# A change to a kernel

A Trainium2 kernel in raw Bass. Each change is traced through the code before it is run; then its result is given, and at the end why.

## The inputs

The reference program's inputs, by name, type and shape:

~~~text
x: float32 [16, 128, 1024]
ctx_4096: float32 [16, 128, 1024]
L0_ffn_A: float32 [8, 16, 1024]
L0_ffn_B: float32 [8, 1024, 16]
L0_ffn_Wr: float32 [8, 1024]
L0_ffn_br: float32 [8]
~~~

## The kernel

This version passes the check below.

~~~python
from contextlib import ExitStack
import numpy as np
import concourse.bass as bass
from concourse import mybir
from concourse.alu_op_type import AluOpType as ALU
FP32 = mybir.dt.float32
FP32R = mybir.dt.float32r
ACT = mybir.ActivationFunctionType
AX = mybir.AxisListType
NSEQ, L, D = 16, 128, 1024
GW = 512
NT = GW // 128
NG = NSEQ * D // GW
HEADS, RANK = 8, 16
HR = HEADS * RANK
LOWN = HR + HEADS
DC = D // 128
GAIN = float(HEADS) * 32.0 / RANK
TOPK = int(2 * np.log(L))
EPS = 1e-5
NEG = -3.0e38
SLOTS = 4
FIRST = 7
LOOPS = 5
SETS = ["F", "G", "Gv", "D1", "D2", "D3", "D4", "C1", "C2", "I"]
PRODUCTS = ("D1", "D2", "D3", "D4")
NSPLIT = 2
def dft_matrices():
    n = np.arange(L)
    even = np.outer(np.arange(1, 64), n) * (2 * np.pi / L)
    odd = np.outer(2 * np.arange(64) + 1, n) * (np.pi / L)
    alt = (-1.0) ** n
    F = np.concatenate([np.ones((1, L)), np.cos(even), alt[None], -np.sin(even)])
    G = np.concatenate([np.cos(odd), -np.sin(odd)])
    Gv = G.copy()
    Gv[:, L - 1] -= G.sum(1)
    C1 = np.concatenate([np.ones((1, L)), 2 * np.cos(even), alt[None], 2 * np.cos(even)]) / L
    zero = np.zeros((1, L))
    C2 = np.concatenate([zero, 2 * np.sin(even), zero, -2 * np.sin(even)]) / L
    D1 = C1 / 2
    D2 = -C2 / 2
    D2[0] = 0.5
    D3 = np.concatenate([np.cos(odd), np.cos(odd)]) / L
    D4 = np.concatenate([-np.sin(odd), np.sin(odd)]) / L
    mats = dict(F=F.T, G=G.T, Gv=Gv.T, C1=C1, C2=C2, D1=D1, D2=D2, D3=D3, D4=D4, I=np.eye(L))
    return np.ascontiguousarray(np.concatenate([mats[k] for k in SETS], 1).astype(np.float32))
def build(nc, x, ctx, A, B, Wr, br, mats, out):
    es = ExitStack()
    with es:
        def sb(name, shape, dtype=FP32):
            return es.enter_context(nc.sbuf_tensor(name, shape, dtype))
        def ps(name, shape):
            return es.enter_context(nc.psum_tensor(name, shape, FP32))
        def sem(name):
            return es.enter_context(nc.semaphore(name))
        M_sb = sb("M_sb", [128, len(SETS) * L])
        M = {k: M_sb[:, i * L:(i + 1) * L] for i, k in enumerate(SETS)}
        SPLIT = SETS[:3 + NSPLIT]
        Mhl = [sb(f"M{p}", [128, len(SPLIT) * L], FP32R) for p in ("hi", "lo")]
        MS = {k: [m[:, i * L:(i + 1) * L] for m in Mhl] for i, k in enumerate(SPLIT)}
        X = sb("X", [128, NSEQ * D])
        CTX = [sb(f"CTX{i}", [128, D]) for i in range(2)]
        Chl = [[sb(f"C{p}{i}", [128, GW], FP32R) for p in ("hi", "lo")] for i in range(2)]
        q = sb("q", [128, GW])
        qhl = [sb(f"q{p}", [128, GW], FP32R) for p in ("hi", "lo")]
        K = [sb(f"K{i}", [128, GW]) for i in range(SLOTS)]
        Ks = [sb(f"Ks{i}", [128, GW]) for i in range(SLOTS)]
        V = [sb(f"V{i}", [128, GW]) for i in range(SLOTS)]
        Vs = [sb(f"Vs{i}", [128, GW]) for i in range(SLOTS)]
        QK = sb("QK", [128, 2, GW])
        top8 = sb("top8", [128, NT, 8])
        ninth = sb("ninth", [128, NT, 8])
        left1 = sb("left1", [128, NT, L])
        left2 = [sb(f"left2{i}", [128, NT, L]) for i in range(2)]
        E = [sb(f"E{i}", [128, NT, L]) for i in range(2)]
        dtop = sb("dtop", [128, NT, TOPK])
        etop = sb("etop", [128, NT, TOPK])
        stop = sb("stop", [128, NT])
        lnsum = sb("lnsum", [128, NT])
        shift = [sb(f"shift{i}", [128, NT]) for i in range(2)]
        WT = sb("WT", [128, GW])
        WThl = [sb(f"WT{p}", [128, GW], FP32R) for p in ("hi", "lo")]
        PW = sb("PW", [128, 4, GW])
        PWhl = [[sb(f"PW{p}{i}", [128, GW], FP32R) for p in ("hi", "lo")] for i in range(NSPLIT)]
        x2 = [sb(f"x2{i}", [128, D]) for i in range(2)]
        xT = [sb(f"xT{i}", [128, GW]) for i in range(2)]
        ABT = sb("ABT", [128, DC, LOWN])
        BT = sb("BT", [128, D])
        BThl = [sb(f"BT{p}", [128, D], FP32R) for p in ("hi", "lo")]
        pw = PW[:, :, :].rearrange("p (a b) c -> p a (b c)", a=2)
        A_sb, W_sb = pw[:, 0, :], pw[0:HEADS, 1, :]
        B_sb = x2[0][:, :].rearrange("p (h c r) -> p h c r", h=HEADS, r=RANK)
        B_by = x2[1][:, :].rearrange("p (c h r) -> p c h r", h=HEADS, r=RANK)
        br_sb = sb("br_sb", [128, HEADS])
        amean = sb("amean", [128, 2])
        consts = sb("consts", [128, 3])
        ast = sb("ast", [128, 2, 6])
        st1 = sb("st1", [128, 2, 6])
        mv1 = [sb(f"mv1{i}", [128, 2]) for i in range(2)]
        nm1 = sb("nm1", [128, 2])
        rs1 = [sb(f"rs1{i}", [128, 2]) for i in range(2)]
        st2 = sb("st2", [128, 2, 6])
        mv2 = sb("mv2", [128, 2])
        ve2 = sb("ve2", [128, 1])
        rs2 = sb("rs2", [128, 1])
        lraw = sb("lraw", [128, HEADS])
        lg = sb("lg", [128, HEADS])
        lmax = sb("lmax", [128, 1])
        le = sb("le", [128, HEADS])
        lsum = sb("lsum", [128, 1])
        lrec = sb("lrec", [128, 1])
        sc = sb("sc", [128, HEADS])
        z = sb("z", [128, HEADS, RANK])
        ffn = sb("ffn", [128, D])
        zThl = [sb(f"zT{p}", [128, 128], FP32R) for p in ("hi", "lo")]
        pKV = ps("pKV", [128, GW])
        pQ = ps("pQ", [128, GW])
        pC = ps("pC", [128, NT, L])
        pT = ps("pT", [128, GW])
        pWc = ps("pWc", [128, GW])
        pWn = ps("pWn", [128, GW])
        pO = ps("pO", [128, GW])
        pL = ps("pL", [128, GW])
        setup_banks = (pT, pO, pWc, pWn)
        pLow, pZ = pL[:, 0:LOWN], pL[:, 256:384]
        d_mat, d_AW, d_B = sem("d_mat"), sem("d_AW"), sem("d_B")
        d_x = [sem(f"d_x{i}") for i in range(2)]
        d_ctx = [sem(f"d_ctx{i}") for i in range(2)]
        d_ks = [sem(f"d_ks{i}") for i in range(SLOTS)]
        d_vs = [sem(f"d_vs{i}") for i in range(SLOTS)]
        d_out = sem("d_out")
        t_setup, t_K, t_Q, t_V, t_C, t_WT, t_Wc, t_Wn, t_O, t_XT, t_low, t_zT, t_F = (
            sem("t_" + n) for n in "setup K Q V C WT Wc Wn O XT low zT F".split())
        a_setup, a_q, a_K, a_V, a_etop, a_ln, a_E, a_left, a_F, a_PWhi, a_WT, a_WThi, a_Chi, a_XT, a_le, a_zT = (
            sem("a_" + n) for n in "setup q K V etop ln E left F PWhi WT WThi Chi XT le zT".split())
        v_setup, v_stat, v_stats, v_QK, v_top, v_left1, v_nine, v_left2, v_dtop, v_stop, v_shift0, v_shift = (
            sem("v_" + n) for n in "setup stat stats QK top left1 nine left2 dtop stop shift0 shift".split())
        v_PW, v_x2, v_st, v_mv2, v_lraw, v_lmax, v_lg, v_lrec, v_sc, v_z, v_zTlo, v_BT, v_Mhi, v_M, v_prep, v_init, v_apart = (
            sem("v_" + n) for n in "PW x2 st mv2 lraw lmax lg lrec sc z zTlo BT Mhi M prep init apart".split())
        g_B, g_PWlo, g_qlo, g_WTlo, g_out, g_setup, g_rsa, g_rs1, g_W, g_rsb, g_rs2 = (sem("g_" + n) for n in "B PWlo qlo WTlo out setup rsa rs1 W rsb rs2".split())
        c_Clo = sem("c_Clo")
        block = es.enter_context(nc.Block())
        class At:
            def __init__(self, j, off):
                self.j, self.off = j, off
                self.half = off % 2
                self.r2, self.r4 = off % 2, off % 4
                self.seq_r2 = off // 2 % 2
            def __sub__(self, lag):
                return At(self.j, self.off - lag)
            def exists(self):
                return not isinstance(self.j, int) or 0 <= SLOTS * self.j + self.off < NG
            def count(self, each=1, more=0):
                return self.j * (SLOTS * each) + ((self.off + 1) * each + more)
            def seqs(self, each=1, more=0):
                return self.j * (SLOTS // 2 * each) + ((self.off // 2 + 1) * each + more)
            def turns(self, each):
                return self.j * each + (self.off // SLOTS + 1) * each
            def seq(self):
                return self.j * (SLOTS // 2) + self.off // 2
            def col(self, half=0):
                return self.j * (SLOTS // 2 * D) + (self.off // 2 * D + half * GW)
        def wait(eng, semaphore, value):
            if not isinstance(value, int) or value > 0:
                eng.wait_ge(semaphore, value)
        def wait_apart(eng, semaphore, value):
            wait(eng, semaphore, value)
            if not isinstance(value, int):
                eng.sem_inc(v_apart, 1)
        def split_product(bank, left, right, start=True, stop=True):
            (lh, ll), (rh, rl) = left, right
            nc.tensor.matmul(bank, lh, rh, start=start, stop=False)
            nc.tensor.matmul(bank, lh, rl, start=False, stop=False)
            return nc.tensor.matmul(bank, ll, rh, start=False, stop=stop)
        def slots(eng, one_slot, setup={}):
            for s in range(-1, FIRST):
                if s in setup:
                    setup[s]()
                one_slot(At(0, s))
            with eng.Fori(0, LOOPS) as j:
                for k in range(SLOTS):
                    one_slot(At(j, FIRST + k))
            for s in range(FIRST, NG + 5 - SLOTS * LOOPS):
                one_slot(At(LOOPS, s))
        cols = [slice(h * GW, (h + 1) * GW) for h in range(2)]
        tiles = [slice(t * 128, (t + 1) * 128) for t in range(NT)]
        @block.sync
        def _(sp):
            sp.dma_start(X[:, 0:D], x[0]).then_inc(d_x[0], 16)
            sp.dma_start(M_sb[:, :], mats).then_inc(d_mat, 16)
            sp.dma_start(CTX[0][:, :], ctx[0]).then_inc(d_ctx[0], 16)
            sp.dma_start(A_sb, A.rearrange("h r d -> (h r) d")).then_inc(d_AW, 16)
            sp.dma_start(W_sb, Wr).then_inc(d_AW, 16)
            sp.dma_start(CTX[1][:, :], ctx[1]).then_inc(d_ctx[1], 16)
            sp.dma_start(br_sb[:, :], br.partition_broadcast(128)).then_inc(d_B, 16)
            sp.dma_start(B_sb.rearrange("p h c r -> p h (c r)"),
                         B.rearrange("h (p c) r -> p h (c r)", p=128)).then_inc(d_B, 16)
            sp.dma_start(X[:, D:2 * D], x[1]).then_inc(d_x[1], 16)
            sp.wait_ge(d_x[0], 16)
            sp.dma_start(X[:, 2 * D:3 * D], x[2]).then_inc(d_x[0], 16)
            def slot(s):
                nxt = s - (-6)
                if s.half == 1 and s.exists() and nxt.exists():
                    r = nxt.seq_r2
                    wait(sp, d_x[r], (s - (-2)).turns(16))
                    sp.dma_start(X[:, bass.ds(nxt.col(), D)],
                                 x[bass.ds(nxt.seq(), 1)].rearrange("a p d -> (a p) d")).then_inc(d_x[r], 16)
                if s.exists():
                    r = s.r4
                    wait(sp, a_K, s.count())
                    sp.dma_start(Ks[r][1:64, :], K[r][65:128, :]).then_inc(d_ks[r], 16)
                    sp.dma_start(Ks[r][64:128, :], K[r][0:64, :]).then_inc(d_ks[r], 16)
                    sp.dma_start(Ks[r][0:1, :], CTX[s.seq_r2][127:128, cols[s.half]]).then_inc(d_ks[r], 16)
                    wait(sp, a_V, s.count())
                    sp.dma_start(Vs[r][0:64, :], V[r][64:128, :]).then_inc(d_vs[r], 16)
                    sp.dma_start(Vs[r][64:128, :], V[r][0:64, :]).then_inc(d_vs[r], 16)
                nxt = s - (-4)
                if s.half == 1 and s.exists() and nxt.exists():
                    r = s.seq_r2
                    for g in (s - 1, s):
                        wait(sp, d_ks[g.r4], g.turns(48))
                    sp.dma_start(CTX[r][:, :],
                                 ctx[bass.ds(nxt.seq(), 1)].rearrange("a p d -> (a p) d")).then_inc(d_ctx[r], 16)
                f = s - 5
                if f.half == 1 and f.exists():
                    wait(sp, g_out, f.seqs(2))
                    sp.dma_start(out[bass.ds(f.seq(), 1)].rearrange("a p d -> (a p) d"),
                                 X[:, bass.ds(f.col(), D)]).then_inc(d_out, 16)
            slots(sp, slot)
            sp.wait_ge(d_out, 16 * NSEQ)
        @block.tensor
        def _(pe):
            mm = nc.tensor.matmul
            def weights_A():
                pe.wait_ge(v_setup, 1)
                for u in range(DC // 2):
                    for c in (2 * u, 2 * u + 1):
                        at, to = slice(c * 128, (c + 1) * 128), c % 2 * LOWN
                        nc.tensor.transpose(setup_banks[u][:, to:to + HR], A_sb[:, at], M["I"])
                        last = nc.tensor.transpose(setup_banks[u][:, to + HR:to + LOWN], W_sb[:, at],
                                                   M["I"][0:HEADS, 0:HEADS])
                    last.then_inc(t_setup, 1)
            def weights_B():
                pe.wait_ge(g_B, 1)
                pe.wait_ge(a_setup, DC // 2)
                for u in range(2):
                    for c in range(4):
                        last = nc.tensor.transpose(setup_banks[2 + u][:, tiles[c]],
                                                   B_by[:, 4 * u + c, :, :].rearrange("p h r -> p (h r)"), M["I"])
                    last.then_inc(t_setup, 1)
            def slot(s):
                c, g, h, e, f = s - 1, s - 2, s - 3, s - 4, s - 5
                if e.exists():
                    wait(pe, v_x2, e.count())
                    for t in range(NT):
                        at = e.half * GW + t * 128
                        last = nc.tensor.transpose(pO[:, tiles[t]], x2[e.seq_r2][:, at:at + 128], M["I"])
                    last.then_inc(t_XT, 1)
                if s.exists():
                    ctx_halves = [m[:, :] for m in Chl[s.r2]]
                    wait(pe, c_Clo, s.count())
                    wait(pe, a_V, s.count(1, -1))
                    split_product(pKV[:, :], MS["F"], ctx_halves).then_inc(t_K, 1)
                if c.exists():
                    wait(pe, v_QK, c.count(2))
                    wait(pe, a_E, c.count(2, -2))
                    for t in range(NT):
                        mm(pC[:, t, :], QK[:, 0, tiles[t]], M["C1"], start=True, stop=False)
                        last = mm(pC[:, t, :], QK[:, 1, tiles[t]], M["C2"], start=False, stop=True)
                    last.then_inc(t_C, 1)
                if g.exists():
                    wait(pe, g_W, g.count(2))
                    for t in range(NT):
                        last = nc.tensor.transpose(pT[:, tiles[t]], E[g.r2][:, t, :], M["I"])
                    last.then_inc(t_WT, 1)
                if e.exists():
                    wait(pe, a_XT, e.count())
                    if e.half == 0:
                        wait(pe, v_zTlo, e.seqs(1, -1))
                    for t in range(NT):
                        chunk = e.half * NT + t
                        last = mm(pLow, xT[e.r2][:, tiles[t]], ABT[:, chunk, :],
                                  start=(chunk == 0), stop=(chunk == DC - 1))
                    if e.half == 1:
                        last.then_inc(t_low, 1)
                if h.exists():
                    for p in range(NSPLIT, 4):
                        wait(pe, v_PW, h.count(4, p - 3))
                        mm(pO[:, :], M[PRODUCTS[p]], PW[:, p, :], start=(p == NSPLIT), stop=False)
                    for p in range(NSPLIT):
                        wait(pe, g_PWlo, h.count(NSPLIT, p + 1 - NSPLIT))
                        last = split_product(pO[:, :], MS[PRODUCTS[p]], [m[:, :] for m in PWhl[p]],
                                             start=(NSPLIT == 4 and p == 0), stop=(p == NSPLIT - 1))
                    last.then_inc(t_O, 1)
                if f.half == 1 and f.exists():
                    wait(pe, v_zTlo, f.seqs())
                    if h.exists():
                        wait(pe, v_PW, h.count(4))
                    for b, bank in enumerate((pWc, pWn)):
                        split_product(bank[:, :], [m[:, :] for m in zThl], [m[:, cols[b]] for m in BThl])\
                            .then_inc(t_F, 1)
                if s.exists():
                    wait(pe, g_qlo, s.count())
                    wait(pe, v_QK, s.count(2, -2))
                    split_product(pQ[:, :], MS["F"], [m[:, :] for m in qhl]).then_inc(t_Q, 1)
                    wait(pe, a_K, s.count())
                    split_product(pKV[:, :], MS["Gv"], ctx_halves).then_inc(t_V, 1)
                if g.exists():
                    w_halves = [m[:, :] for m in WThl]
                    wait(pe, g_WTlo, g.count())
                    if not h.exists():
                        wait(pe, a_setup, DC // 2 + 2)
                    if f.half == 1 and f.exists():
                        wait(pe, a_F, f.seqs(2, -1))
                    split_product(pWc[:, :], MS["F"], w_halves).then_inc(t_Wc, 1)
                    if f.half == 1 and f.exists():
                        wait(pe, a_F, f.seqs(2))
                    split_product(pWn[:, :], MS["G"], w_halves).then_inc(t_Wn, 1)
                if e.half == 1 and e.exists():
                    wait(pe, v_z, e.seqs())
                    nc.tensor.transpose(pZ, z[:, :, :].rearrange("p h r -> p (h r)"), M["I"]).then_inc(t_zT, 1)
            pe.wait_ge(d_mat, 16)
            pe.wait_ge(v_M, 1)
            slots(pe, slot, {1: weights_A, 2: weights_B, 3: lambda: pe.wait_ge(v_M, 2), 4: lambda: pe.wait_ge(v_BT, 2)})
        @block.scalar
        def _(act):
            act.preload_act_table_set("natural_log_exp_and_others")
            def weights_A():
                for u in range(DC // 2):
                    act.wait_ge(t_setup, u + 1)
                    act.copy(ABT[:, 2 * u:2 * u + 2, :],
                             setup_banks[u][:, 0:2 * LOWN].rearrange("p (c n) -> p c n", c=2)).then_inc(a_setup, 1)
            def weights_B():
                for u in range(2):
                    act.wait_ge(t_setup, DC // 2 + u + 1)
                    act.copy(BT[:, :].rearrange("k (p c) -> k c p", c=DC)[:, 4 * u:4 * u + 4, :],
                             setup_banks[2 + u][:, :].rearrange("k (c p) -> k c p", c=4)).then_inc(a_setup, 1)
            def leave(s):
                e, n = s - 4, s - (-1)
                if s.exists():
                    wait(act, t_V, s.count())
                    act.copy(V[s.r4][:, :], pKV[:, :]).then_inc(a_V, 1)
                if e.half == 1 and e.exists():
                    wait(act, t_zT, e.seqs())
                    act.copy(zThl[0][:, :], pZ).then_inc(a_zT, 1)
                if n.exists():
                    wait(act, g_rs1, n.seqs())
                    for to in (q, qhl[0]):
                        act.activation(to[:, :], X[:, bass.ds(n.col(n.half), GW)], ACT.Identity,
                                       bias=rs1[n.seq_r2][:, 1:2], scale=rs1[n.seq_r2][:, 0:1]).then_inc(a_q, 1)
            def slot(s):
                c, g, h, e, f, n = s - 1, s - 2, s - 3, s - 4, s - 5, s - (-1)
                if e.exists():
                    wait(act, t_XT, e.count())
                    act.copy(xT[e.r2][:, :], pO[:, :]).then_inc(a_XT, 1)
                if s.exists():
                    wait(act, t_K, s.count())
                    act.copy(K[s.r4][:, :], pKV[:, :]).then_inc(a_K, 1)
                if h.exists():
                    for p in range(NSPLIT):
                        wait(act, v_PW, h.count(4, p - 3))
                        act.copy(PWhl[p][0][:, :], PW[:, p, :]).then_inc(a_PWhi, 1)
                if n.exists():
                    if n.half == 0:
                        wait(act, d_ctx[n.seq_r2], n.turns(16))
                    act.copy(Chl[n.r2][0][:, :], CTX[n.seq_r2][:, cols[n.half]]).then_inc(a_Chi, 1)
                if g.exists():
                    wait(act, t_WT, g.count())
                    act.copy(WThl[0][:, :], pT[:, :]).then_inc(a_WThi, 1)
                    act.copy(WT[:, :], pT[:, :]).then_inc(a_WT, 1)
                early = c.exists() and not g.exists()
                if early:
                    leave(s)
                if c.exists():
                    wait(act, v_dtop, c.count())
                    act.activation(etop[:, :, :], dtop[:, :, :], ACT.Exp).then_inc(a_etop, 1)
                if c.exists():
                    wait(act, v_stop, c.count())
                    act.activation(lnsum[:, :], stop[:, :], ACT.Ln).then_inc(a_ln, 1)
                for u in range(2):
                    if c.exists():
                        wait(act, v_shift, c.count())
                        for t in (2 * u, 2 * u + 1):
                            last = act.activation(E[c.r2][:, t, :], pC[:, t, :], ACT.Exp,
                                                  bias=shift[c.r2][:, t:t + 1])
                        last.then_inc(a_E, 1)
                        for t in (2 * u, 2 * u + 1):
                            last = act.activation(left2[c.r2][:, t, :], left2[c.r2][:, t, :], ACT.Exp,
                                                  bias=shift[c.r2][:, t:t + 1])
                        last.then_inc(a_left, 1)
                    if u == 0 and e.half == 1 and e.exists():
                        wait(act, v_lg, e.seqs())
                        act.activation(le[:, :], lg[:, :], ACT.Exp, accum_out=lsum[:, :]).then_inc(a_le, 1)
                    if f.half == 1 and f.exists():
                        wait(act, g_out, f.seqs(2, u - 3))
                        wait(act, t_F, f.seqs(2, u - 1))
                        act.copy(ffn[:, cols[u]], (pWc, pWn)[u][:, :]).then_inc(a_F, 1)
                if not early:
                    leave(s)
            slots(act, slot, {1: weights_A, 2: weights_B})
        @block.gpsimd
        def _(pool):
            def rstd(n):
                mv, rs = mv1[n.seq_r2], rs1[n.seq_r2]
                wait(pool, v_stats, n.seqs())
                pool.tensor_tensor(nm1[:, 0:1], mv[:, 0:1], consts[:, 1:2], ALU.mult).then_inc(g_rsa, 1)
                pool.tensor_tensor(nm1[:, 1:2], mv[:, 1:2], consts[:, 2:3], ALU.add).then_inc(g_rsa, 1)
                wait(pool, g_rsa, n.seqs(3, -1))
                pool.tensor_tensor(rs[:, 0:1], nm1[:, 1:2], consts[:, 0:1], ALU.pow).then_inc(g_rsa, 1)
                wait(pool, g_rsa, n.seqs(3))
                pool.tensor_tensor(rs[:, 1:2], nm1[:, 0:1], rs[:, 0:1], ALU.mult).then_inc(g_rs1, 1)
            def slot(s):
                c, g, h, f, n = s - 1, s - 2, s - 3, s - 5, s - (-1)
                if h.exists():
                    for p in range(NSPLIT):
                        hi, lo = PWhl[p]
                        wait(pool, a_PWhi, h.count(NSPLIT, p + 1 - NSPLIT))
                        pool.tensor_tensor(lo[:, :], PW[:, p, :], hi[:, :].bitcast(FP32), ALU.subtract).then_inc(g_PWlo, 1)
                if s.exists():
                    hi, lo = qhl
                    wait(pool, a_q, s.count(2))
                    pool.tensor_tensor(lo[:, :], q[:, :], hi[:, :].bitcast(FP32), ALU.subtract).then_inc(g_qlo, 1)
                if s.exists() and n.exists():
                    hi, lo = Chl[n.r2]
                    wait(pool, a_Chi, n.count())
                    pool.tensor_tensor(lo[:, :], CTX[n.seq_r2][:, cols[n.half]], hi[:, :].bitcast(FP32),
                                       ALU.subtract).then_inc(c_Clo, 1)
                if g.exists():
                    hi, lo = WThl
                    wait(pool, a_WT, g.count())
                    pool.tensor_tensor(lo[:, :], WT[:, :], hi[:, :].bitcast(FP32),
                                       ALU.subtract).then_inc(g_WTlo, 1)
                if n.half == 0 and n.exists():
                    rstd(n)
                if c.exists():
                    for u in range(2):
                        at = slice(2 * u, 2 * u + 2)
                        wait(pool, a_left, c.count(2, u - 1))
                        pool.tensor_tensor(E[c.r2][:, at, :], E[c.r2][:, at, :], left2[c.r2][:, at, :],
                                           ALU.subtract).then_inc(g_W, 1)
                if h.half == 1 and h.exists():
                    wait(pool, v_mv2, h.seqs())
                    pool.tensor_tensor(ve2[:, :], mv2[:, 1:2], consts[:, 2:3], ALU.add).then_inc(g_rsb, 1)
                    wait(pool, g_rsb, h.seqs())
                    pool.tensor_tensor(rs2[:, :], ve2[:, :], consts[:, 0:1], ALU.pow).then_inc(g_rs2, 1)
                if f.half == 1 and f.exists():
                    for b in range(2):
                        wait(pool, a_F, f.seqs(2, b - 1))
                        pool.tensor_tensor(X[:, bass.ds(f.col(b), GW)], ffn[:, cols[b]],
                                           x2[f.seq_r2][:, cols[b]], ALU.add).then_inc(g_out, 1)
            for i, value in enumerate((-0.5, -1.0, EPS)):
                pool.memset(consts[:, i:i + 1], value).then_inc(g_setup, 1)
            pool.wait_ge(g_setup, 3)
            def weights():
                pool.wait_ge(d_B, 32)
                pool.tensor_copy(B_by.rearrange("p c h r -> p h c r"), B_sb).then_inc(g_B, 1)
            slots(pool, slot, {1: weights})
        @block.vector
        def _(dve):
            def weights():
                dve.wait_ge(d_AW, 32)
                done = 0
                for rows, m in ((HR, A_sb), (HEADS, W_sb)):
                    dve.bn_stats(ast[0:rows, 0, :], m[:, cols[0]]).then_inc(v_prep, 1)
                    dve.bn_stats(ast[0:rows, 1, :], m[:, cols[1]]).then_inc(v_prep, 1)
                    dve.wait_ge(v_prep, done + 2)
                    dve.bn_aggr(amean[0:rows, :], ast[0:rows, :, :]).then_inc(v_prep, 1)
                    dve.wait_ge(v_prep, done + 3)
                    dve.tensor_scalar(m[:, :], m[:, :], amean[0:rows, 0:1], None, ALU.subtract).then_inc(v_prep, 1)
                    done += 4
                    dve.wait_ge(v_prep, done)
                dve.memset(lmax[:, :], 0.0).then_inc(v_setup, 1)
            def split_matrices(first, last):
                at = slice(first * L, last * L)
                dve.tensor_copy(Mhl[0][:, at], M_sb[:, at]).then_inc(v_Mhi, 1)
                dve.wait_ge(v_Mhi, 1 if first == 0 else 2)
                dve.tensor_tensor(Mhl[1][:, at], M_sb[:, at], Mhl[0][:, at].bitcast(FP32), ALU.subtract).then_inc(v_M, 1)
            def first_slot():
                dve.wait_ge(d_mat, 16)
                split_matrices(0, 3)
                hi, lo = Chl[0]
                dve.wait_ge(a_Chi, 1)
                dve.tensor_tensor(lo[:, :], CTX[0][:, cols[0]], hi[:, :].bitcast(FP32), ALU.subtract).then_inc(c_Clo, 1)
                weights()
            def split_B():
                split_matrices(3, len(SPLIT))
                dve.wait_ge(a_setup, DC // 2 + 2)
                dve.tensor_copy(BThl[0][:, :], BT[:, :]).then_inc(v_BT, 1)
                dve.wait_ge(v_BT, 1)
                dve.tensor_tensor(BThl[1][:, :], BT[:, :], BThl[0][:, :].bitcast(FP32), ALU.subtract).then_inc(v_BT, 1)
            def statistics(n):
                wait(dve, d_x[n.seq_r2], n.turns(16))
                for b in range(2):
                    dve.bn_stats(st1[:, b, :], X[:, bass.ds(n.col(b), GW)]).then_inc(v_stat, 1)
                wait_apart(dve, v_stat, n.seqs(2))
                dve.bn_aggr(mv1[n.seq_r2][:, :], st1[:, :, :]).then_inc(v_stats, 1)
            def products(s):
                wait(dve, t_Q, s.count())
                wait(dve, a_K, s.count())
                dve.tensor_tensor(QK[:, 0, :], pQ[:, :], K[s.r4][:, :], ALU.mult).then_inc(v_QK, 1)
                wait(dve, d_ks[s.r4], s.turns(48))
                dve.tensor_tensor(QK[:, 1, :], pQ[:, :], Ks[s.r4][:, :], ALU.mult).then_inc(v_QK, 1)
            def slot(s):
                c, h, e, nxt = s - 1, s - 3, s - 4, s - (-2)
                ffn_here = e.half == 1 and e.exists()
                if h.exists():
                    r = h.r4
                    wait(dve, t_Wc, h.count())
                    dve.tensor_tensor(PW[:, 0, :], pWc[:, :], K[r][:, :], ALU.mult).then_inc(v_PW, 1)
                    dve.tensor_tensor(PW[:, 1, :], pWc[:, :], Ks[r][:, :], ALU.mult).then_inc(v_PW, 1)
                    wait(dve, t_Wn, h.count())
                    wait(dve, a_V, h.count())
                    dve.tensor_tensor(PW[:, 2, :], pWn[:, :], V[r][:, :], ALU.mult).then_inc(v_PW, 1)
                    wait(dve, d_vs[r], h.turns(32))
                    dve.tensor_tensor(PW[:, 3, :], pWn[:, :], Vs[r][:, :], ALU.mult).then_inc(v_PW, 1)
                early = c.exists() and not (s - 2).exists()
                if early:
                    products(s)
                if c.exists():
                    wait_apart(dve, t_C, c.count())
                    for t in range(NT):
                        dve.max(top8[:, t, :], pC[:, t, :]).then_inc(v_top, 1)
                    wait(dve, v_top, c.count(NT))
                    dve.tensor_tensor(dtop[:, :, 0:8], top8[:, :, :], top8[:, :, 0:1].broadcast_to([128, NT, 8]),
                                      ALU.subtract)
                    for t in range(NT):
                        dve.match_replace(left1[:, t, :], top8[:, t, :], pC[:, t, :], NEG).then_inc(v_left1, 1)
                    wait(dve, v_left1, c.count(NT))
                    dve.reduce_max(ninth[:, :, 0:1], left1[:, :, :], AX.X).then_inc(v_nine, 1)
                    wait(dve, v_nine, c.count())
                    dve.tensor_tensor(dtop[:, :, 8:9], ninth[:, :, 0:1], top8[:, :, 0:1],
                                      ALU.subtract).then_inc(v_dtop, 1)
                    for t in range(NT):
                        dve.match_replace(left2[c.r2][:, t, :], ninth[:, t, :], left1[:, t, :], NEG)\
                           .then_inc(v_left2, 1)
                    wait(dve, a_etop, c.count())
                    dve.reduce_sum(stop[:, :], etop[:, :, :], AX.X).then_inc(v_stop, 1)
                if ffn_here:
                    wait(dve, t_low, e.seqs())
                    wait(dve, g_rs2, e.seqs())
                    dve.scalar_tensor_tensor(lraw[:, :], pLow[:, HR:LOWN], rs2[:, :], br_sb[:, :],
                                             ALU.mult, ALU.add).then_inc(v_lraw, 1)
                if c.exists():
                    wait(dve, a_ln, c.count())
                    dve.scalar_tensor_tensor(shift[c.r2][:, :], top8[:, :, 0], -1.0, lnsum[:, :],
                                             ALU.mult, ALU.subtract).then_inc(v_shift, 1)
                if ffn_here:
                    wait(dve, v_lraw, e.seqs())
                    dve.reduce_max(lmax[:, :], lraw[:, :], AX.X).then_inc(v_lmax, 1)
                    wait(dve, v_lmax, e.seqs())
                    dve.tensor_scalar(lg[:, :], lraw[:, :], lmax[:, :], None, ALU.subtract).then_inc(v_lg, 1)
                if s.half == 0 and nxt.exists():
                    statistics(nxt)
                if h.exists():
                    mine = x2[h.seq_r2][:, cols[h.half]]
                    if h.half == 0:
                        wait(dve, g_out, h.seqs(2, -4))
                    wait(dve, t_O, h.count())
                    dve.tensor_tensor(mine, pO[:, :], X[:, bass.ds(h.col(h.half), GW)], ALU.add).then_inc(v_x2, 1)
                    wait(dve, v_x2, h.count())
                    dve.bn_stats(st2[:, h.half, :], mine).then_inc(v_st, 1)
                if ffn_here:
                    wait(dve, a_le, e.seqs())
                    dve.reciprocal(lrec[:, :], lsum[:, :]).then_inc(v_lrec, 1)
                    wait(dve, v_lrec, e.seqs())
                    dve.tensor_scalar(sc[:, :], le[:, :], lrec[:, :], GAIN, ALU.mult, ALU.mult).then_inc(v_sc, 1)
                    wait(dve, v_sc, e.seqs())
                    dve.scalar_tensor_tensor(z[:, :, :], pLow[:, 0:HR].rearrange("p (h r) -> p h r", h=HEADS), rs2[:, :],
                                             sc[:, :].rearrange("p (h a) -> p h a", a=1).broadcast_to([128, HEADS, RANK]),
                                             ALU.mult, ALU.mult).then_inc(v_z, 1)
                if s.exists() and not early:
                    products(s)
                if ffn_here:
                    wait(dve, a_zT, e.seqs())
                    dve.tensor_tensor(zThl[1][:, :], pZ, zThl[0][:, :].bitcast(FP32), ALU.subtract).then_inc(v_zTlo, 1)
                if h.half == 1 and h.exists():
                    wait_apart(dve, v_st, h.count())
                    dve.bn_aggr(mv2[:, :], st2[:, :, :]).then_inc(v_mv2, 1)
            dve.memset(ninth[:, :, :], NEG).then_inc(v_init, 1)
            dve.wait_ge(v_init, 1)
            slots(dve, slot, {-1: lambda: statistics(At(0, 0)), 0: first_slot, 3: split_B})
_INS = ["x", "ctx_4096", "L0_ffn_A", "L0_ffn_B", "L0_ffn_Wr", "L0_ffn_br"]
def kernel(**inputs):
    import concourse.bacc as bacc
    from concourse.bass_utils import run_bass_kernel_spmd
    nc = bacc.Bacc("TRN2", target_bir_lowering=False, num_devices=1)
    arrays = {f"in_{n}": np.ascontiguousarray(inputs[n]) for n in _INS}
    arrays["in_mats"] = dft_matrices()
    args = [nc.dram_tensor(n, a.shape, mybir.dt.from_np(a.dtype), kind="ExternalInput").ap()
            for n, a in arrays.items()]
    out = nc.dram_tensor("out_0", (NSEQ, L, D), FP32, kind="ExternalOutput").ap()
    build(nc, *args, out)
    r = run_bass_kernel_spmd(nc, [arrays], core_ids=[0])
    return r.results[0]["out_0"]
~~~

## The check

Each version is built for the chip and then run in the instruction-level simulator with its race detector on. The run must end, and the outputs must be finite and agree with the reference within bounds. A version can fail by a data race, a semaphore race, a deadlock, NaN or inf, wrong values, a read of memory that it has not written, or a refusal by the build. The simulator fills memory that was never written with NaN and refuses most reads of bytes that still belong to an earlier tile.

## Change 1, to the kernel above

~~~diff
--- before.py
+++ after.py
@@ -24,7 +24,7 @@
 LOOPS = 5
 SETS = ["F", "G", "Gv", "D1", "D2", "D3", "D4", "C1", "C2", "I"]
 PRODUCTS = ("D1", "D2", "D3", "D4")
-NSPLIT = 2
+NSPLIT = 1
 def dft_matrices():
     n = np.arange(L)
     even = np.outer(np.arange(1, 64), n) * (2 * np.pi / L)
@@ -57,6 +57,7 @@
         M = {k: M_sb[:, i * L:(i + 1) * L] for i, k in enumerate(SETS)}
         SPLIT = SETS[:3 + NSPLIT]
         Mhl = [sb(f"M{p}", [128, len(SPLIT) * L], FP32R) for p in ("hi", "lo")]
+        at_first, at_later = slice(0, 3 * L), slice(3 * L, len(SPLIT) * L)
         MS = {k: [m[:, i * L:(i + 1) * L] for m in Mhl] for i, k in enumerate(SPLIT)}
         X = sb("X", [128, NSEQ * D])
         CTX = [sb(f"CTX{i}", [128, D]) for i in range(2)]
@@ -131,13 +132,13 @@
         d_out = sem("d_out")
         t_setup, t_K, t_Q, t_V, t_C, t_WT, t_Wc, t_Wn, t_O, t_XT, t_low, t_zT, t_F = (
             sem("t_" + n) for n in "setup K Q V C WT Wc Wn O XT low zT F".split())
-        a_setup, a_q, a_K, a_V, a_etop, a_ln, a_E, a_left, a_F, a_PWhi, a_WT, a_WThi, a_Chi, a_XT, a_le, a_zT = (
-            sem("a_" + n) for n in "setup q K V etop ln E left F PWhi WT WThi Chi XT le zT".split())
-        v_setup, v_stat, v_stats, v_QK, v_top, v_left1, v_nine, v_left2, v_dtop, v_stop, v_shift0, v_shift = (
-            sem("v_" + n) for n in "setup stat stats QK top left1 nine left2 dtop stop shift0 shift".split())
-        v_PW, v_x2, v_st, v_mv2, v_lraw, v_lmax, v_lg, v_lrec, v_sc, v_z, v_zTlo, v_BT, v_Mhi, v_M, v_prep, v_init, v_apart = (
-            sem("v_" + n) for n in "PW x2 st mv2 lraw lmax lg lrec sc z zTlo BT Mhi M prep init apart".split())
-        g_B, g_PWlo, g_qlo, g_WTlo, g_out, g_setup, g_rsa, g_rs1, g_W, g_rsb, g_rs2 = (sem("g_" + n) for n in "B PWlo qlo WTlo out setup rsa rs1 W rsb rs2".split())
+        a_setup, a_split, a_q, a_K, a_V, a_etop, a_ln, a_E, a_left, a_F, a_PWhi, a_WT, a_WThi, a_Chi, a_XT, a_le, a_zT = (
+            sem("a_" + n) for n in "setup split q K V etop ln E left F PWhi WT WThi Chi XT le zT".split())
+        v_stat, v_stats, v_QK, v_top, v_left1, v_nine, v_left2, v_dtop, v_stop, v_shift0, v_shift = (
+            sem("v_" + n) for n in "stat stats QK top left1 nine left2 dtop stop shift0 shift".split())
+        v_PW, v_x2, v_st, v_mv2, v_lraw, v_lmax, v_lg, v_lrec, v_sc, v_z, v_zTlo, v_Mhi, v_M, v_prep, v_init, v_apart = (
+            sem("v_" + n) for n in "PW x2 st mv2 lraw lmax lg lrec sc z zTlo Mhi M prep init apart".split())
+        g_B, g_split, g_PWlo, g_qlo, g_WTlo, g_out, g_setup, g_rsa, g_rs1, g_W, g_rsb, g_rs2 = (sem("g_" + n) for n in "B split PWlo qlo WTlo out setup rsa rs1 W rsb rs2".split())
         c_Clo = sem("c_Clo")
         block = es.enter_context(nc.Block())
         class At:
@@ -232,7 +233,7 @@
         def _(pe):
             mm = nc.tensor.matmul
             def weights_A():
-                pe.wait_ge(v_setup, 1)
+                pe.wait_ge(v_prep, 8)
                 for u in range(DC // 2):
                     for c in (2 * u, 2 * u + 1):
                         at, to = slice(c * 128, (c + 1) * 128), c % 2 * LOWN
@@ -261,6 +262,9 @@
                     wait(pe, c_Clo, s.count())
                     wait(pe, a_V, s.count(1, -1))
                     split_product(pKV[:, :], MS["F"], ctx_halves).then_inc(t_K, 1)
+                if f.half == 1 and f.exists():
+                    wait(pe, v_z, f.seqs())
+                    nc.tensor.transpose(pZ, z[:, :, :].rearrange("p h r -> p (h r)"), M["I"]).then_inc(t_zT, 1)
                 if c.exists():
                     wait(pe, v_QK, c.count(2))
                     wait(pe, a_E, c.count(2, -2))
@@ -273,16 +277,13 @@
                     for t in range(NT):
                         last = nc.tensor.transpose(pT[:, tiles[t]], E[g.r2][:, t, :], M["I"])
                     last.then_inc(t_WT, 1)
-                if e.exists():
+                if e.half == 1 and e.exists():
                     wait(pe, a_XT, e.count())
-                    if e.half == 0:
-                        wait(pe, v_zTlo, e.seqs(1, -1))
                     for t in range(NT):
                         chunk = e.half * NT + t
                         last = mm(pLow, xT[e.r2][:, tiles[t]], ABT[:, chunk, :],
                                   start=(chunk == 0), stop=(chunk == DC - 1))
-                    if e.half == 1:
-                        last.then_inc(t_low, 1)
+                    last.then_inc(t_low, 1)
                 if h.exists():
                     for p in range(NSPLIT, 4):
                         wait(pe, v_PW, h.count(4, p - 3))
@@ -292,6 +293,13 @@
                         last = split_product(pO[:, :], MS[PRODUCTS[p]], [m[:, :] for m in PWhl[p]],
                                              start=(NSPLIT == 4 and p == 0), stop=(p == NSPLIT - 1))
                     last.then_inc(t_O, 1)
+                if e.half == 0 and e.exists():
+                    wait(pe, a_XT, e.count())
+                    wait(pe, v_zTlo, e.seqs(1, -1))
+                    for t in range(NT):
+                        chunk = e.half * NT + t
+                        last = mm(pLow, xT[e.r2][:, tiles[t]], ABT[:, chunk, :],
+                                  start=(chunk == 0), stop=(chunk == DC - 1))
                 if f.half == 1 and f.exists():
                     wait(pe, v_zTlo, f.seqs())
                     if h.exists():
@@ -316,12 +324,9 @@
                     if f.half == 1 and f.exists():
                         wait(pe, a_F, f.seqs(2))
                     split_product(pWn[:, :], MS["G"], w_halves).then_inc(t_Wn, 1)
-                if e.half == 1 and e.exists():
-                    wait(pe, v_z, e.seqs())
-                    nc.tensor.transpose(pZ, z[:, :, :].rearrange("p h r -> p (h r)"), M["I"]).then_inc(t_zT, 1)
             pe.wait_ge(d_mat, 16)
             pe.wait_ge(v_M, 1)
-            slots(pe, slot, {1: weights_A, 2: weights_B, 3: lambda: pe.wait_ge(v_M, 2), 4: lambda: pe.wait_ge(v_BT, 2)})
+            slots(pe, slot, {1: weights_A, 2: weights_B, 3: lambda: pe.wait_ge(g_split, 1), 6: lambda: pe.wait_ge(g_split, 2)})
         @block.scalar
         def _(act):
             act.preload_act_table_set("natural_log_exp_and_others")
@@ -335,14 +340,15 @@
                     act.wait_ge(t_setup, DC // 2 + u + 1)
                     act.copy(BT[:, :].rearrange("k (p c) -> k c p", c=DC)[:, 4 * u:4 * u + 4, :],
                              setup_banks[2 + u][:, :].rearrange("k (c p) -> k c p", c=4)).then_inc(a_setup, 1)
+            def halves():
+                act.wait_ge(a_setup, DC // 2 + 2)
+                act.copy(BThl[0][:, :], BT[:, :]).then_inc(a_split, 1)
+                act.copy(Mhl[0][:, at_later], M_sb[:, at_later]).then_inc(a_split, 1)
             def leave(s):
                 e, n = s - 4, s - (-1)
                 if s.exists():
                     wait(act, t_V, s.count())
                     act.copy(V[s.r4][:, :], pKV[:, :]).then_inc(a_V, 1)
-                if e.half == 1 and e.exists():
-                    wait(act, t_zT, e.seqs())
-                    act.copy(zThl[0][:, :], pZ).then_inc(a_zT, 1)
                 if n.exists():
                     wait(act, g_rs1, n.seqs())
                     for to in (q, qhl[0]):
@@ -356,6 +362,9 @@
                 if s.exists():
                     wait(act, t_K, s.count())
                     act.copy(K[s.r4][:, :], pKV[:, :]).then_inc(a_K, 1)
+                if f.half == 1 and f.exists():
+                    wait(act, t_zT, f.seqs())
+                    act.copy(zThl[0][:, :], pZ).then_inc(a_zT, 1)
                 if h.exists():
                     for p in range(NSPLIT):
                         wait(act, v_PW, h.count(4, p - 3))
@@ -368,7 +377,7 @@
                     wait(act, t_WT, g.count())
                     act.copy(WThl[0][:, :], pT[:, :]).then_inc(a_WThi, 1)
                     act.copy(WT[:, :], pT[:, :]).then_inc(a_WT, 1)
-                early = c.exists() and not g.exists()
+                early = c.exists() and not h.exists()
                 if early:
                     leave(s)
                 if c.exists():
@@ -397,7 +406,7 @@
                         act.copy(ffn[:, cols[u]], (pWc, pWn)[u][:, :]).then_inc(a_F, 1)
                 if not early:
                     leave(s)
-            slots(act, slot, {1: weights_A, 2: weights_B})
+            slots(act, slot, {1: weights_A, 2: weights_B, 3: halves})
         @block.gpsimd
         def _(pool):
             def rstd(n):
@@ -420,16 +429,16 @@
                     hi, lo = qhl
                     wait(pool, a_q, s.count(2))
                     pool.tensor_tensor(lo[:, :], q[:, :], hi[:, :].bitcast(FP32), ALU.subtract).then_inc(g_qlo, 1)
+                if g.exists():
+                    hi, lo = WThl
+                    wait(pool, a_WT, g.count())
+                    pool.tensor_tensor(lo[:, :], WT[:, :], hi[:, :].bitcast(FP32),
+                                       ALU.subtract).then_inc(g_WTlo, 1)
                 if s.exists() and n.exists():
                     hi, lo = Chl[n.r2]
                     wait(pool, a_Chi, n.count())
                     pool.tensor_tensor(lo[:, :], CTX[n.seq_r2][:, cols[n.half]], hi[:, :].bitcast(FP32),
                                        ALU.subtract).then_inc(c_Clo, 1)
-                if g.exists():
-                    hi, lo = WThl
-                    wait(pool, a_WT, g.count())
-                    pool.tensor_tensor(lo[:, :], WT[:, :], hi[:, :].bitcast(FP32),
-                                       ALU.subtract).then_inc(g_WTlo, 1)
                 if n.half == 0 and n.exists():
                     rstd(n)
                 if c.exists():
@@ -454,7 +463,12 @@
             def weights():
                 pool.wait_ge(d_B, 32)
                 pool.tensor_copy(B_by.rearrange("p c h r -> p h c r"), B_sb).then_inc(g_B, 1)
-            slots(pool, slot, {1: weights})
+            def halves():
+                pool.wait_ge(a_split, 2)
+                pool.tensor_tensor(Mhl[1][:, at_later], M_sb[:, at_later], Mhl[0][:, at_later].bitcast(FP32),
+                                   ALU.subtract).then_inc(g_split, 1)
+                pool.tensor_tensor(BThl[1][:, :], BT[:, :], BThl[0][:, :].bitcast(FP32), ALU.subtract).then_inc(g_split, 1)
+            slots(pool, slot, {1: weights, 3: halves})
         @block.vector
         def _(dve):
             def weights():
@@ -469,39 +483,24 @@
                     dve.tensor_scalar(m[:, :], m[:, :], amean[0:rows, 0:1], None, ALU.subtract).then_inc(v_prep, 1)
                     done += 4
                     dve.wait_ge(v_prep, done)
-                dve.memset(lmax[:, :], 0.0).then_inc(v_setup, 1)
-            def split_matrices(first, last):
-                at = slice(first * L, last * L)
-                dve.tensor_copy(Mhl[0][:, at], M_sb[:, at]).then_inc(v_Mhi, 1)
-                dve.wait_ge(v_Mhi, 1 if first == 0 else 2)
-                dve.tensor_tensor(Mhl[1][:, at], M_sb[:, at], Mhl[0][:, at].bitcast(FP32), ALU.subtract).then_inc(v_M, 1)
             def first_slot():
                 dve.wait_ge(d_mat, 16)
-                split_matrices(0, 3)
+                dve.tensor_copy(Mhl[0][:, at_first], M_sb[:, at_first]).then_inc(v_Mhi, 1)
+                dve.wait_ge(v_Mhi, 1)
+                dve.tensor_tensor(Mhl[1][:, at_first], M_sb[:, at_first], Mhl[0][:, at_first].bitcast(FP32),
+                                  ALU.subtract).then_inc(v_M, 1)
                 hi, lo = Chl[0]
                 dve.wait_ge(a_Chi, 1)
                 dve.tensor_tensor(lo[:, :], CTX[0][:, cols[0]], hi[:, :].bitcast(FP32), ALU.subtract).then_inc(c_Clo, 1)
                 weights()
-            def split_B():
-                split_matrices(3, len(SPLIT))
-                dve.wait_ge(a_setup, DC // 2 + 2)
-                dve.tensor_copy(BThl[0][:, :], BT[:, :]).then_inc(v_BT, 1)
-                dve.wait_ge(v_BT, 1)
-                dve.tensor_tensor(BThl[1][:, :], BT[:, :], BThl[0][:, :].bitcast(FP32), ALU.subtract).then_inc(v_BT, 1)
             def statistics(n):
                 wait(dve, d_x[n.seq_r2], n.turns(16))
                 for b in range(2):
                     dve.bn_stats(st1[:, b, :], X[:, bass.ds(n.col(b), GW)]).then_inc(v_stat, 1)
                 wait_apart(dve, v_stat, n.seqs(2))
                 dve.bn_aggr(mv1[n.seq_r2][:, :], st1[:, :, :]).then_inc(v_stats, 1)
-            def products(s):
-                wait(dve, t_Q, s.count())
-                wait(dve, a_K, s.count())
-                dve.tensor_tensor(QK[:, 0, :], pQ[:, :], K[s.r4][:, :], ALU.mult).then_inc(v_QK, 1)
-                wait(dve, d_ks[s.r4], s.turns(48))
-                dve.tensor_tensor(QK[:, 1, :], pQ[:, :], Ks[s.r4][:, :], ALU.mult).then_inc(v_QK, 1)
             def slot(s):
-                c, h, e, nxt = s - 1, s - 3, s - 4, s - (-2)
+                c, h, e, f, nxt = s - 1, s - 3, s - 4, s - 5, s - (-2)
                 ffn_here = e.half == 1 and e.exists()
                 if h.exists():
                     r = h.r4
@@ -513,9 +512,9 @@
                     dve.tensor_tensor(PW[:, 2, :], pWn[:, :], V[r][:, :], ALU.mult).then_inc(v_PW, 1)
                     wait(dve, d_vs[r], h.turns(32))
                     dve.tensor_tensor(PW[:, 3, :], pWn[:, :], Vs[r][:, :], ALU.mult).then_inc(v_PW, 1)
-                early = c.exists() and not (s - 2).exists()
-                if early:
-                    products(s)
+                if f.half == 1 and f.exists():
+                    wait(dve, a_zT, f.seqs())
+                    dve.tensor_tensor(zThl[1][:, :], pZ, zThl[0][:, :].bitcast(FP32), ALU.subtract).then_inc(v_zTlo, 1)
                 if c.exists():
                     wait_apart(dve, t_C, c.count())
                     for t in range(NT):
@@ -557,28 +556,33 @@
                         wait(dve, g_out, h.seqs(2, -4))
                     wait(dve, t_O, h.count())
                     dve.tensor_tensor(mine, pO[:, :], X[:, bass.ds(h.col(h.half), GW)], ALU.add).then_inc(v_x2, 1)
+                if ffn_here:
+                    wait(dve, a_le, e.seqs())
+                    dve.reciprocal(lrec[:, :], lsum[:, :]).then_inc(v_lrec, 1)
+                if h.exists():
                     wait(dve, v_x2, h.count())
                     dve.bn_stats(st2[:, h.half, :], mine).then_inc(v_st, 1)
                 if ffn_here:
-                    wait(dve, a_le, e.seqs())
-                    dve.reciprocal(lrec[:, :], lsum[:, :]).then_inc(v_lrec, 1)
                     wait(dve, v_lrec, e.seqs())
                     dve.tensor_scalar(sc[:, :], le[:, :], lrec[:, :], GAIN, ALU.mult, ALU.mult).then_inc(v_sc, 1)
+                if s.exists():
+                    wait(dve, t_Q, s.count())
+                    wait(dve, a_K, s.count())
+                    dve.tensor_tensor(QK[:, 0, :], pQ[:, :], K[s.r4][:, :], ALU.mult).then_inc(v_QK, 1)
+                if ffn_here:
                     wait(dve, v_sc, e.seqs())
                     dve.scalar_tensor_tensor(z[:, :, :], pLow[:, 0:HR].rearrange("p (h r) -> p h r", h=HEADS), rs2[:, :],
                                              sc[:, :].rearrange("p (h a) -> p h a", a=1).broadcast_to([128, HEADS, RANK]),
                                              ALU.mult, ALU.mult).then_inc(v_z, 1)
-                if s.exists() and not early:
-                    products(s)
-                if ffn_here:
-                    wait(dve, a_zT, e.seqs())
-                    dve.tensor_tensor(zThl[1][:, :], pZ, zThl[0][:, :].bitcast(FP32), ALU.subtract).then_inc(v_zTlo, 1)
+                if s.exists():
+                    wait(dve, d_ks[s.r4], s.turns(48))
+                    dve.tensor_tensor(QK[:, 1, :], pQ[:, :], Ks[s.r4][:, :], ALU.mult).then_inc(v_QK, 1)
                 if h.half == 1 and h.exists():
                     wait_apart(dve, v_st, h.count())
                     dve.bn_aggr(mv2[:, :], st2[:, :, :]).then_inc(v_mv2, 1)
             dve.memset(ninth[:, :, :], NEG).then_inc(v_init, 1)
             dve.wait_ge(v_init, 1)
-            slots(dve, slot, {-1: lambda: statistics(At(0, 0)), 0: first_slot, 3: split_B})
+            slots(dve, slot, {-1: lambda: statistics(At(0, 0)), 0: first_slot})
 _INS = ["x", "ctx_4096", "L0_ffn_A", "L0_ffn_B", "L0_ffn_Wr", "L0_ffn_br"]
 def kernel(**inputs):
     import concourse.bacc as bacc
~~~

### Trace

1. Hunks in order.
   - `NSPLIT` 2→1; `SPLIT`, `Mhl`, `PWhl` shrink.
   - `at_first`/`at_later` slices added.
   - `a_split`, `g_split` added; `v_setup`, `v_BT` dropped.
   - PE: `weights_A` waits `v_prep` 8. The z transpose (bank `pL`) moves to the next slot under `f`. `pLow` matmuls stay in place for `e.half == 1`, but for half 0 they move behind the `pO` products, with their `a_XT` wait. Setup waits become `g_split`.
   - Act: `halves`; the `zThl[0]` copy moves into the slot; `early` lasts one slot longer.
   - Pool: WTlo goes before Clo; `halves` added.
   - DVE: splitting of D and B removed, `lmax` memset removed, zTlo moved up, early products removed, reciprocal and z interleaved.

2. NSPLIT=1. `SPLIT` is F, G, Gv, D1, so each `Mhl` is 4·128 = 512 columns; `at_first` is 0:384 and `at_later` is 384:512. Products run p=1,2,3 with `start=(p == 1)`, then p=0 as a split product with stop. For h=0 the waits are `v_PW` ≥ 2, 3, 4 and `g_PWlo` ≥ 1. Pool's single lo per slot waits `a_PWhi` ≥ 1. The counts agree.

3. Setup. `v_prep` is raised four times for each of two matrices, so 8 follows the last subtraction. Act's `halves` before slot 3 waits `a_setup` 6 and raises `a_split` to 2. Pool waits 2, writes `Mhl[1]` later columns (`g_split` 1), then `BThl[1]` (2). PE waits 1 before slot 3, where D1 is first used (h=0), and 2 before slot 6, where `BThl` is first used (f=1). Writers precede readers. `lmax` is written by `reduce_max` before its own read, so the lost memset leaves no unwritten read.

4. Can the removed early products deadlock slots 1 and 2? Slot 1: DVE waits `t_C` for c=0, which needs `v_QK` 2 from slot 0. Act's early `leave(1)` waits `t_V`(1); PE there needs `g_qlo`(1) and `v_QK` ≥ 2, both available. DVE then meets `a_etop`, `a_ln`, and issues QK for 1. Slot 2: Act's early `leave(2)` needs `t_V`(2), which needs `v_QK` 4 from the end of DVE slot 1; PE's `g_WTlo` wait comes after `t_V`. The chain proceeds.

5. The z path. z of sequence 0 is written in DVE slot 5 (e=1). In slot 6 (f=1) PE waits `v_z` 1 and transposes into `pZ`; Act copies after its K copy; DVE subtracts after its PW products and raises `v_zTlo` 1. PE's half-0 `pLow` (e=2) waits `v_zTlo` 1 before its start=True matmul in the same bank. The odd half in slot 7 has no start flag and no transpose between, so the has_written bits survive. `v_z` also follows DVE's reads of `pLow`. This path closes.

6. Pool's swap: WTlo waits `a_WT`, Clo waits `a_Chi`. Act raises Chi before WT in one slot and neither depends on Pool's swapped work in that slot. No cycle.

7. The moved `a_XT` wait. Bank `pO` serves two purposes in a slot. PE first runs `nc.tensor.transpose(pO[:, tiles[t]], x2...)` and raises `t_XT`; Act runs `act.copy(xT[e.r2][:, :], pO[:, :]).then_inc(a_XT, 1)`; later PE runs `mm(pO[:, :], M[PRODUCTS[p]], PW[:, p, :], start=(p == NSPLIT), ...)`. The old code put `wait(pe, a_XT, e.count())` between them for both halves. Now for `e.half == 0` that wait is below the products. Does something else hold the first product until Act has read `pO`?
   Take slot 4, the first: e=0, h=1, c=3, g=2; f=-1 does not exist. PE waits after the transposes:
   - `c_Clo` ≥ 5 and `a_V` ≥ 4: from Pool and Act in slot 3.
   - `v_QK` ≥ 8: DVE slot 3.
   - `a_E` ≥ 6: E of 2, from Act slot 3.
   - `g_W` ≥ 6: Pool slot 3.
   - for p=1, `v_PW` ≥ 6: DVE's second product of h=1 in slot 4.

8. Could `v_PW` carry the order indirectly? DVE in slot 4 waits `t_Wc` ≥ 2 and `t_Wn` ≥ 2 (PE slot 3), `a_V` ≥ 2 (long past) and the `d_vs` of that slot. None follows Act's slot-4 `xT` copy, which itself waits `t_XT` 1, raised only in PE slot 4. The one wait that does follow the copy is `g_PWlo` for p=0, through Act's in-order PWhi copy; but it stands after matmuls p=1, 2, 3 have written `pO`.
   A middle trip, slot 8 (e=4, f=3): the added `v_z` ≥ 2 comes from DVE slot 7, and DVE raises `v_zTlo`, the moved zTlo after `a_zT`, only behind its four PW products; PE waits for it after the product loop. So it does not help either. The last even e, at slot 34 (e=30, h=31), has the same shape. In odd-e slots the wait is still ahead.

9. Consequence: Act's read of all 512 columns of `pO` and PE's start=True write of the same bank and partitions are unordered in every even-e slot from 4 on. The Trainium skill's PSUM page says that a TensorE write beside a ScalarE read of one bank and quadrant is a collision the hardware does not arbitrate, and that PSUM is to be semaphore-guarded by bank and quadrant. PE's program order does not bind Act.

10. Weighing: setup, counts, the z path and the early slots close; no deadlock was found. The missing order on `pO` exists on every schedule, since no chain of increments covers it, and a race detector meets it first in slot 4, before any value is compared. Wrong `xT` values would be a later result of the same fault. A data race is the forecast.

Verdict before the run: it fails with a data race (chance of passing: 5 in 100).

### Result

The version failed with a data race.

~~~text
PsumBankConflict: PSUM bank conflict (core 0): PE WRITE(pO) and the earlier Activation READ(pO) both use PSUM bank 6, partitions 0-31, and nothing orders them: the earlier instruction is Activation instruction #67 and engine PE is only synchronized with Activation instructions through #64.
Prior Instruction I-1513 : ACT TensorCopy wait:S[t_XT]>=1 out=[dt.float32@xT0_set:[[512, 128], [1, 512]]] in=[dt.float32@pO_set:[[512, 128], [1, 512]]]  update:S[a_XT]++1
Current Instruction I-485 :  PE Matmult wait:S[v_PW]>=6 out=[dt.float32@pO_set:[[512, 128], [1, 512]]] in=[dt.float32@PW_set+512:[[2048, 128], [1, 512]], dt.float32@M_sb_set+512:[[1280, 128], [1, 128]]] start_tensor_calc=True stop_tensor_calc=False tile_size=(128, 128) tile_position=(0, 0) 
~~~

## Trying a fix

Steps 7 to 9 found this: Activation #67 is the `xT` copy of slot 4 (`t_XT` >= 1), PE's write is product p=1 of h=1 (`v_PW` >= 6), and PE is synchronized only through #64. The even half's `a_XT` wait must precede the products again.

~~~diff
--- before.py
+++ after.py
@@ -278,6 +278,7 @@
                         last = nc.tensor.transpose(pT[:, tiles[t]], E[g.r2][:, t, :], M["I"])
                     last.then_inc(t_WT, 1)
+                if e.exists():
+                    wait(pe, a_XT, e.count())
                 if e.half == 1 and e.exists():
-                    wait(pe, a_XT, e.count())
                     for t in range(NT):
                         chunk = e.half * NT + t
@@ -295,5 +296,4 @@
                     last.then_inc(t_O, 1)
                 if e.half == 0 and e.exists():
-                    wait(pe, a_XT, e.count())
                     wait(pe, v_zTlo, e.seqs(1, -1))
                     for t in range(NT):
~~~

PE now waits for `a_XT` in every slot with an e before it overwrites `pO`, while the even `pLow` matmuls stay behind the products. Act makes the copy first in its slot and needs only `t_XT`, already raised, so no cycle arises and no count changes. The remaining risk is a second fault hidden behind slot 4, in the moved z path from slot 6 on; its order, and that of the setup split, closes on recounting. Chance of passing: 88 in 100.

The patched version passed the check.

The pass confirms that the `pO` order was the one fault that this check found, and that the z path from slot 6 and the setup split hold in the simulator; the patched version was not run on a chip. The patch cures the fault. It gives up only the moved wait's chance to let products start before the `xT` copy ends; the even `pLow` matmuls stay behind the products.

## Why change 1 failed

Before the change, one `a_XT` wait ahead of the products served both halves: it made `xT` ready for the `pLow` matmuls and released `pO` for reuse. The rule comes from the checker's message and the Trainium skill's PSUM page: a TensorE write and a ScalarE read of one bank and quadrant need a semaphore between them. If the two overlapped on a chip, the page says, a colliding read mostly returns wrong data and the run completes with an error.

The trace in hindsight. Steps 7 and 8 decided it: step 7 found the moved wait, and step 8 showed that `v_PW` carries no order from the copy. The recount agrees with both, and NG is 32, so the last even e is 30, in slot 34, as stated. The result settles the doubt over an indirect order. The patched version alters only the place of this wait, so the z path, the swapped Pool work and the setup waits of steps 3 to 6 raised no fault in that run.

To carry over. When a wait moves together with the work it seems to serve, check every other access that it ordered, in PSUM or in SBUF: here `a_XT` guarded both the read of `xT` and the reuse of `pO` by the next matmul.
